# A change to a kernel

A Trainium2 kernel in Tile. Each change is traced through the code before it is run; then its result is given, and at the end why.

## The inputs

The reference program's inputs, by name, type and shape:

~~~text
x: float32 [64, 256, 256]
ctx_1024: float32 [64, 120, 256]
g_xattn: float32 [2]
g_ffn: float32 [2]
L0_xattn_Wq: float32 [1024, 256]
L0_xattn_Wk: float32 [1024, 256]
L0_xattn_Wv: float32 [1024, 256]
L0_xattn_Wo: float32 [256, 1024]
L0_xattn_bo: float32 [256]
L0_ffn_gate_w: float32 [256, 8]
L0_ffn_gate_b: float32 [8]
L0_ffn_expert_w: float32 [8, 256, 256]
L0_ffn_expert_b: float32 [8, 256]
L1_xattn_wq: float32 [256, 256]
L1_xattn_bq: float32 [256]
L1_xattn_wk: float32 [256, 256]
L1_xattn_bk: float32 [256]
L1_xattn_wv: float32 [256, 256]
L1_xattn_bv: float32 [256]
L1_xattn_wo: float32 [256, 256]
L1_xattn_bo: float32 [256]
L1_ffn_router_indices: int32 [512, 2]
L1_ffn_routing_weights: float32 [512, 8]
L1_ffn_gate_up_proj: float32 [8, 256, 512]
L1_ffn_gate_up_proj_bias: float32 [8, 512]
L1_ffn_down_proj: float32 [8, 256, 256]
L1_ffn_down_proj_bias: float32 [8, 256]
~~~

## The kernel

This version passes the check below.

~~~python
from contextlib import ExitStack
import concourse.bass as bass
import concourse.tile as tile
from concourse import mybir
from concourse.masks import make_identity
from concourse._compat import with_exitstack
F32 = mybir.dt.float32
I32 = mybir.dt.int32
AF = mybir.ActivationFunctionType
ALU = mybir.AluOpType
AX = mybir.AxisListType
P = 128
D = 256
NQ = 256
NK = 120
NB = 2
NT = NB * NQ // P
TOK = NB * NQ
CTX = NB * NK
H0, D0 = 16, 64
H1, D1 = 16, 16
NC0 = H0 * D0 // P
NE = 8
VW = 2 * D1
EPS = 1e-5
THRESHOLD = 0.1
ALPHA = 1.702
LIMIT = 7.0
@with_exitstack
def kernel_body(
    ctx: ExitStack,
    tc: tile.TileContext,
    x,
    ctxT,
    g,
    wqT0,
    wkT0,
    wvT0,
    woT0,
    bo0,
    gate_w,
    gate_b,
    expert_w,
    expert_b,
    wq1,
    bq1,
    wk1,
    bk1,
    wv1,
    bv1,
    wo1,
    bo1,
    ridx,
    rw,
    gu_w,
    gu_b,
    dn_w,
    dn_b,
    out,
    n_groups,
):
    nc = tc.nc
    PSUM = bass.MemoryType.PSUM
    const = ctx.enter_context(tc.tile_pool(name="const", bufs=1))
    wp = ctx.enter_context(tc.tile_pool(name="weights", bufs=1))
    xp = ctx.enter_context(tc.tile_pool(name="x", bufs=3))
    cp = ctx.enter_context(tc.tile_pool(name="ctx", bufs=3))
    lnp = ctx.enter_context(tc.tile_pool(name="ln", bufs=2))
    xnp = ctx.enter_context(tc.tile_pool(name="xn", bufs=1))
    t4 = ctx.enter_context(tc.tile_pool(name="t4", bufs=4))
    qp = ctx.enter_context(tc.tile_pool(name="q", bufs=2))
    kp = ctx.enter_context(tc.tile_pool(name="k", bufs=2))
    vp = ctx.enter_context(tc.tile_pool(name="v", bufs=2))
    exp_f = ctx.enter_context(tc.tile_pool(name="exp_f", bufs=4))
    exp_b = ctx.enter_context(tc.tile_pool(name="exp_b", bufs=4))
    atp = ctx.enter_context(tc.tile_pool(name="attnT", bufs=6))
    aop = ctx.enter_context(tc.tile_pool(name="ao", bufs=1))
    bdp = ctx.enter_context(tc.tile_pool(name="bd", bufs=2))
    sm = ctx.enter_context(tc.tile_pool(name="small", bufs=4))
    ps_s = ctx.enter_context(tc.tile_pool(name="ps_s", bufs=2, space=PSUM))
    ps_m = ctx.enter_context(tc.tile_pool(name="ps_m", bufs=4, space=PSUM))
    def mm_psum():
        return ps_m.tile([P, 512], F32, tag="mm", name="mm")
    def t_psum():
        return ps_m.tile([P, 512], F32, tag="mm", name="tp")
    xv = x.rearrange("(b p c) d -> p b (c d)", p=P, c=NQ // P)
    ov = out.rearrange("(b p c) d -> p b (c d)", p=P, c=NQ // P)
    ctxv = ctxT.rearrange("(k p) n -> p k n", p=P)
    def load_group(gi):
        xt = xp.tile([P, NT, D], F32, tag="x", name="xt")
        nc.sync.dma_start(
            out=xt.rearrange("p (b c) d -> p b (c d)", b=NB),
            in_=xv[:, gi * NB : (gi + 1) * NB, :],
        )
        ct = cp.tile([P, 2, CTX], F32, tag="ct", name="ct")
        nc.sync.dma_start(out=ct, in_=ctxv[:, :, gi * CTX : (gi + 1) * CTX])
        return xt, ct
    first = load_group(0)
    def weight(ap, name, k):
        n = ap.shape[-1]
        t = wp.tile([P, k, n], F32, tag=name, name=name)
        nc.sync.dma_start(out=t, in_=ap.rearrange("(k p) n -> p k n", p=P))
        return t
    def rows(ap, name):
        n = ap.shape[-1]
        t = const.tile([P, n], F32, tag=name, name=name)
        nc.sync.dma_start(out=t, in_=ap.partition_broadcast(P))
        return t
    def plain(ap, name, dtype=F32):
        t = const.tile(list(ap.shape), dtype, tag=name, name=name)
        nc.sync.dma_start(out=t, in_=ap)
        return t
    ident = const.tile([P, P], F32, tag="ident", name="ident")
    make_identity(nc, ident)
    mhalf = const.tile([P, NT], F32, tag="mhalf", name="mhalf")
    nc.gpsimd.memset(mhalf, -0.5)
    wk0_s = weight(wkT0, "wk0", 2)
    wv0_s = weight(wvT0, "wv0", 2)
    wq0_s = weight(wqT0, "wq0", 2)
    g_s = rows(g, "g")
    bo0_s = rows(bo0, "bo0")
    wo0_s = weight(woT0, "wo0", NC0)
    gw_s = weight(gate_w, "gw", 2)
    gb_s = rows(gate_b, "gb")
    ew_s = wp.tile([P, 2, NE, D], F32, tag="ew", name="ew")
    for k in range(2):
        nc.sync.dma_start(
            out=ew_s[:, k], in_=expert_w[:, k * P : (k + 1) * P, :].rearrange("e p n -> p e n")
        )
    def padded(ap, name):
        t = const.tile([P, ap.shape[-1]], F32, tag=name, name=name)
        nc.gpsimd.memset(t, 0.0)
        nc.sync.dma_start(out=t[: ap.shape[0], :], in_=ap)
        return t
    eb_s = padded(expert_b, "eb")
    wT = const.tile([P, TOK], F32, tag="wT", name="wT")
    nc.gpsimd.memset(wT, 0.0)
    wq1_s = weight(wq1, "wq1", 2)
    wk1_s = weight(wk1, "wk1", 2)
    wv1_s = weight(wv1, "wv1", 2)
    wo1_s = weight(wo1, "wo1", 2)
    bq1_s = plain(bq1, "bq1")
    bk1_s = plain(bk1, "bk1")
    bv1_s = rows(bv1, "bv1")
    bo1_s = rows(bo1, "bo1")
    tg = const.tile([P, 4], F32, tag="tg", name="tg")
    nc.scalar.activation(tg, g_s, AF.Tanh)
    tg_x0, tg_x1, tg_f0, tg_f1 = (tg[:, i : i + 1] for i in range(4))
    nc.vector.tensor_scalar(bo0_s, bo0_s, tg_x0, None, ALU.mult)
    nc.vector.tensor_scalar(bo1_s, bo1_s, tg_x1, None, ALU.mult)
    hmask8 = const.tile([P, 8], F32, tag="hmask8", name="hmask8")
    nc.gpsimd.memset(hmask8, 1.0)
    nc.gpsimd.affine_select(
        out=hmask8, in_=hmask8, compare_op=ALU.is_ge, fill=0.0,
        base=0, pattern=[[-D1, 8]], channel_multiplier=1,
    )
    nc.gpsimd.affine_select(
        out=hmask8, in_=hmask8, compare_op=ALU.is_ge, fill=0.0,
        base=D1 - 1, pattern=[[D1, 8]], channel_multiplier=-1,
    )
    hmask = const.tile([P, 4], F32, tag="hmask", name="hmask")
    nc.gpsimd.tensor_tensor(hmask, hmask8[:, :4], hmask8[:, 4:], ALU.add)
    vsp = []
    for i in range(2):
        t = const.tile([NK, NB, H1 // 2, 2 * VW], F32, tag=f"vsp{i}", name=f"vsp{i}")
        nc.gpsimd.memset(t, 0.0)
        vsp.append(t)
    def layernorm_T(xt):
        st = lnp.tile([P, NT, 6], F32, tag="st", name="st")
        mv = lnp.tile([P, NT, 2], F32, tag="mv", name="mv")
        for t in range(NT):
            nc.vector.bn_stats(out=st[:, t, :], in_=xt[:, t, :])
            nc.vector.bn_aggr(out=mv[:, t, :], in_=st[:, t, :])
        rstd = lnp.tile([P, NT], F32, tag="rstd", name="rstd")
        nc.gpsimd.tensor_scalar(rstd, mv[:, :, 1], EPS, None, ALU.add)
        nc.gpsimd.tensor_tensor(rstd, rstd, mhalf, ALU.pow)
        yield 0.5
        xn = xnp.tile([P, NT, D], F32, tag="xn", name="xn")
        for t in range(NT):
            nc.vector.tensor_scalar(
                xn[:, t, :], xt[:, t, :], mv[:, t, 0:1], rstd[:, t : t + 1],
                ALU.subtract, ALU.mult,
            )
        yield 0.5
        xnT = t4.tile([P, 2, TOK], F32, tag="t4", name="xnT")
        for k in range(2):
            tp = t_psum()
            for t in range(NT):
                nc.tensor.transpose(
                    tp[:, t * P : (t + 1) * P], xn[:, t, k * P : (k + 1) * P], ident
                )
            nc.scalar.copy(xnT[:, k, :], tp)
            yield 0.5
        return xnT
    def softmax(sp, scale, pool):
        sv = sp[:, :, : 4 * NK].rearrange("p j (c n) -> p j c n", n=NK)
        mx = sm.tile([P, 2, 4], F32, tag="mx", name="mx")
        nc.vector.tensor_reduce(mx, sv, AX.X, ALU.max)
        ex = pool.tile([P, 2, 4, NK], F32, tag="ex", name="ex")
        nc.vector.tensor_tensor(
            ex, sv, mx.unsqueeze(3).to_broadcast([P, 2, 4, NK]), ALU.subtract
        )
        nc.scalar.activation(ex, ex, AF.Exp, scale=scale)
        s = sm.tile([P, 2, 4], F32, tag="sum", name="sum")
        nc.vector.tensor_reduce(s, ex, AX.X, ALU.add)
        nc.vector.reciprocal(s, s)
        nc.gpsimd.tensor_tensor(
            ex, ex, s.unsqueeze(3).to_broadcast([P, 2, 4, NK]), ALU.mult
        )
        return ex
    def transposed(exs, c):
        tp = t_psum()
        for j in range(2):
            for t in range(2):
                o = (j * 2 + t) * P
                nc.tensor.transpose(tp[:NK, o : o + P], exs[t][:, j, c, :], ident)
        aT = atp.tile([NK, 2, NQ], F32, tag="aT", name="aT")
        nc.scalar.copy(aT.rearrange("p j n -> p (j n)"), tp[:NK, :])
        return aT
    def project_out(xt, ts, aoT, w, n, gate):
        ps = mm_psum()
        for i in range(2):
            for c in range(n):
                nc.tensor.matmul(
                    ps[:, i * D : (i + 1) * D],
                    lhsT=aoT[:, c, i * P : (i + 1) * P],
                    rhs=w[:, c, :],
                    start=(c == 0),
                    stop=(c == n - 1),
                )
            if n > 2 and i == 0:
                yield 0.43 * n
        xs = xt[:, ts : ts + 2, :].rearrange("p t d -> p (t d)")
        nc.vector.scalar_tensor_tensor(xs, ps, gate, xs, ALU.mult, ALU.add)
        yield 0.43 * n
    def add_bias(xt, gated_bias):
        nc.gpsimd.tensor_tensor(
            xt, xt, gated_bias.unsqueeze(1).to_broadcast([P, NT, D]), ALU.add
        )
    def context0(ct):
        kT = kp.tile([P, NC0, CTX], F32, tag="kT", name="kT", bufs=1)
        for c2 in range(NC0 // 2):
            ps = mm_psum()
            for i in range(2):
                c = c2 * 2 + i
                for k in range(2):
                    nc.tensor.matmul(
                        ps[:, i * CTX : (i + 1) * CTX],
                        lhsT=wk0_s[:, k, c * P : (c + 1) * P],
                        rhs=ct[:, k, :],
                        start=(k == 0),
                        stop=(k == 1),
                    )
            nc.scalar.copy(
                kT[:, c2 * 2 : c2 * 2 + 2, :].rearrange("p c n -> p (c n)"), ps[:, : 2 * CTX]
            )
            yield 1.6
        vs = []
        for b in range(NB):
            v = vp.tile([NK, H0 * D0], F32, tag="v0", name="v0")
            for n in range(2):
                ps = mm_psum()
                for k in range(2):
                    nc.tensor.matmul(
                        ps[:NK, :],
                        lhsT=ct[:, k, b * NK : (b + 1) * NK],
                        rhs=wv0_s[:, k, n * 512 : (n + 1) * 512],
                        start=(k == 0),
                        stop=(k == 1),
                    )
                nc.scalar.copy(v[:, n * 512 : (n + 1) * 512], ps[:NK, :])
                yield 1.7
            vs.append(v)
        return kT, vs
    def attention0(xt, xnT, kT, vs):
        nch = NC0 // 2
        def queries(b, hf):
            qT = qp.tile([P, nch, NQ], F32, tag="qT", name="qT")
            for c2 in range(nch // 2):
                ps = mm_psum()
                for i in range(2):
                    c = hf * nch + c2 * 2 + i
                    for k in range(2):
                        nc.tensor.matmul(
                            ps[:, i * NQ : (i + 1) * NQ],
                            lhsT=wq0_s[:, k, c * P : (c + 1) * P],
                            rhs=xnT[:, k, b * NQ : (b + 1) * NQ],
                            start=(k == 0),
                            stop=(k == 1),
                        )
                nc.scalar.copy(
                    qT[:, c2 * 2 : c2 * 2 + 2, :].rearrange("p c n -> p (c n)"), ps
                )
                yield 1.7
            return qT
        def scores(b, hf, qT):
            exs = []
            for t in range(2):
                sp = ps_s.tile([P, 2, 512], F32, tag="sp", name="sp")
                for ci in range(nch):
                    for j in range(2):
                        r = slice(j * D0, (j + 1) * D0)
                        nc.tensor.matmul(
                            sp[:, j, ci * NK : (ci + 1) * NK],
                            lhsT=qT[r, ci, t * P : (t + 1) * P],
                            rhs=kT[r, hf * nch + ci, b * NK : (b + 1) * NK],
                            start=True,
                            stop=True,
                        )
                exs.append(softmax(sp, D0**-0.5, exp_f))
                yield 0.9
            return exs
        def attend(b, hf, exs, aoT):
            for c2 in range(nch // 2):
                aTs = []
                for i in range(2):
                    aTs.append(transposed(exs, c2 * 2 + i))
                    yield 0.45
                ps = mm_psum()
                for i in range(2):
                    for j in range(2):
                        h = 2 * (hf * nch + c2 * 2 + i) + j
                        nc.tensor.matmul(
                            ps[j * D0 : (j + 1) * D0, i * NQ : (i + 1) * NQ],
                            lhsT=vs[b][:, h * D0 : (h + 1) * D0],
                            rhs=aTs[i][:, j, :],
                            start=True,
                            stop=True,
                        )
                c = hf * nch + c2 * 2
                nc.scalar.copy(
                    aoT[:, c : c + 2, :], ps.rearrange("p (i n) -> p i n", i=2)
                )
                yield 1.2
        def finish(b, hf, exs):
            yield from attend(b, hf, exs, aoT[b])
            if hf == 1:
                yield from project_out(xt, b * 2, aoT[b], wo0_s, NC0, tg_x0)
        add_bias(xt, bo0_s)
        aoT = {}
        before = None
        for b in range(NB):
            aoT[b] = aop.tile([P, NC0, NQ], F32, tag="ao0", name="ao0")
            for hf in range(2):
                qT = yield from queries(b, hf)
                exs = yield from scores(b, hf, qT)
                if before is not None:
                    yield from finish(*before)
                before = (b, hf, exs)
        yield from finish(*before)
    def add_weighted_bias(xt, w, bias):
        tp = t_psum()
        for t in range(NT):
            nc.tensor.transpose(tp[:NE, t * P : (t + 1) * P], w[:, t, :], ident)
        nc.scalar.copy(wT[:NE, :], tp[:NE, :])
        yield 0.5
        for tt in range(NT // 2):
            ps = mm_psum()
            for i in range(2):
                t = tt * 2 + i
                nc.tensor.matmul(
                    ps[:, i * D : (i + 1) * D],
                    lhsT=wT[:, t * P : (t + 1) * P],
                    rhs=bias,
                    start=True,
                    stop=True,
                )
            xs = xt[:, tt * 2 : tt * 2 + 2, :].rearrange("p t d -> p (t d)")
            nc.vector.tensor_tensor(xs, ps, xs, ALU.add)
            yield 0.9
    def ffn0(xt):
        xnT = yield from layernorm_T(xt)
        ps = mm_psum()
        for t in range(NT):
            for k in range(2):
                nc.tensor.matmul(
                    ps[:, t * NE : (t + 1) * NE],
                    lhsT=xnT[:, k, t * P : (t + 1) * P],
                    rhs=gw_s[:, k, :],
                    start=(k == 0),
                    stop=(k == 1),
                )
        full = [P, NT, NE]
        w = sm.tile(full, F32, tag="w", name="w")
        s = sm.tile([P, NT], F32, tag="ws", name="ws")
        z = sm.tile([P, NT], F32, tag="wz", name="wz")
        wide = s.unsqueeze(2).to_broadcast(full)
        nc.vector.tensor_tensor(
            w, ps[:, : NT * NE].rearrange("p (t e) -> p t e", t=NT),
            gb_s.unsqueeze(1).to_broadcast(full), ALU.add,
        )
        nc.vector.tensor_reduce(s, w, AX.X, ALU.max)
        nc.vector.tensor_tensor(w, w, wide, ALU.subtract)
        nc.scalar.activation(w, w, AF.Exp)
        yield 1.8
        nc.vector.tensor_reduce(s, w, AX.X, ALU.add)
        nc.vector.reciprocal(s, s)
        nc.vector.tensor_tensor(w, w, wide, ALU.mult)
        nc.vector.scalar_tensor_tensor(w, w, THRESHOLD, w, ALU.is_ge, ALU.mult)
        nc.vector.tensor_reduce(s, w, AX.X, ALU.add)
        nc.vector.tensor_scalar(z, s, 0.0, None, ALU.is_equal)
        nc.vector.tensor_tensor(s, s, z, ALU.add)
        nc.vector.reciprocal(s, s)
        nc.vector.tensor_tensor(w, w, wide, ALU.mult)
        nc.vector.tensor_scalar(w, w, tg_f0, None, ALU.mult)
        yield 1.0
        for t in range(NT):
            for e2 in range(NE // 2):
                ps = mm_psum()
                for k in range(2):
                    nc.tensor.matmul(
                        ps,
                        lhsT=xnT[:, k, t * P : (t + 1) * P],
                        rhs=ew_s[:, k, e2 * 2 : e2 * 2 + 2, :].rearrange("p e n -> p (e n)"),
                        start=(k == 0),
                        stop=(k == 1),
                    )
                for i in range(2):
                    e = e2 * 2 + i
                    nc.vector.scalar_tensor_tensor(
                        xt[:, t, :], ps[:, i * D : (i + 1) * D], w[:, t, e : e + 1],
                        xt[:, t, :], ALU.mult, ALU.add,
                    )
                yield 1.7
            if t == 0:
                yield from add_weighted_bias(xt, w, eb_s)
    def context1(ct, v):
        ps = mm_psum()
        for m in range(2):
            for k in range(2):
                nc.tensor.matmul(
                    ps[:, m * CTX : (m + 1) * CTX],
                    lhsT=wk1_s[:, k, m * P : (m + 1) * P],
                    rhs=ct[:, k, :],
                    start=(k == 0),
                    stop=(k == 1),
                )
        kT = kp.tile([P, 2, CTX], F32, tag="kT1", name="kT1", bufs=1)
        for m in range(2):
            nc.scalar.activation(
                kT[:, m, :], ps[:, m * CTX : (m + 1) * CTX], AF.Identity,
                bias=bk1_s[:, m : m + 1],
            )
        yield 1.6
        ps = mm_psum()
        for b in range(NB):
            for k in range(2):
                nc.tensor.matmul(
                    ps[:NK, b * D : (b + 1) * D],
                    lhsT=ct[:, k, b * NK : (b + 1) * NK],
                    rhs=wv1_s[:, k, :],
                    start=(k == 0),
                    stop=(k == 1),
                )
        pv = ps[:NK, :].rearrange("p (b r i d) -> p b r i d", b=NB, i=2, d=D1)
        bv = bv1_s[:NK, :].rearrange("p (r i d) -> p r i d", i=2, d=D1)
        for i in range(2):
            for b in range(NB):
                o = i * (VW + D1)
                nc.vector.tensor_tensor(
                    v[:, b, :, o : o + D1], pv[:, b, :, i, :], bv[:, :, i, :], ALU.add
                )
        yield 1.7
        return kT
    def attention1(xt, kT, v):
        xnT = yield from layernorm_T(xt)
        qT = t4.tile([P, 2, TOK], F32, tag="t4", name="qT1")
        for m in range(2):
            ps = mm_psum()
            for k in range(2):
                nc.tensor.matmul(
                    ps,
                    lhsT=wq1_s[:, k, m * P : (m + 1) * P],
                    rhs=xnT[:, k, :],
                    start=(k == 0),
                    stop=(k == 1),
                )
            nc.scalar.activation(qT[:, m, :], ps, AF.Identity, bias=bq1_s[:, m : m + 1])
            yield 1.7
        aoT = t4.tile([P, 2, TOK], F32, tag="t4", name="ao1")
        add_bias(xt, bo1_s)
        def scores(b, m):
            kbd = bdp.tile([P, 4, NK], F32, tag="kbd", name="kbd")
            nc.gpsimd.tensor_tensor(
                kbd,
                kT[:, m, b * NK : (b + 1) * NK].unsqueeze(1).to_broadcast([P, 4, NK]),
                hmask.unsqueeze(2).to_broadcast([P, 4, NK]),
                ALU.mult,
            )
            exs = []
            for t in range(2):
                o = b * NQ + t * P
                sp = ps_s.tile([P, 2, 512], F32, tag="sp", name="sp")
                for j in range(2):
                    r = slice(j * 64, (j + 1) * 64)
                    nc.tensor.matmul(
                        sp[:, j, : 4 * NK],
                        lhsT=qT[r, m, o : o + P],
                        rhs=kbd[r].rearrange("p h n -> p (h n)"),
                        start=True,
                        stop=True,
                    )
                exs.append(softmax(sp, D1**-0.5, exp_b))
                yield 0.8
            return exs
        def attend(b, m, exs):
            aTs = []
            for c in range(4):
                aTs.append(transposed(exs, c))
                yield 0.45
            ps = mm_psum()
            for c in (0, 2, 1, 3):
                for j in range(2):
                    r, i = j * 2 + c // 2, c % 2
                    nc.tensor.matmul(
                        ps[r * VW : (r + 1) * VW, :NQ],
                        lhsT=v[:, b, m * 4 + r, i * VW : (i + 1) * VW],
                        rhs=aTs[c][:, j, :],
                        start=(i == 0),
                        stop=(i == 1),
                    )
            nc.scalar.copy(aoT[:, m, b * NQ : (b + 1) * NQ], ps[:, :NQ])
            yield 1.2
        def finish(b, m, exs):
            yield from attend(b, m, exs)
            if m == 1:
                yield from project_out(
                    xt, b * 2, aoT[:, :, b * NQ : (b + 1) * NQ], wo1_s, 2, tg_x1
                )
        before = None
        for b in range(NB):
            for m in range(2):
                exs = yield from scores(b, m)
                if before is not None:
                    yield from finish(*before)
                before = (b, m, exs)
        yield from finish(*before)
    def ffn1(xt):
        shape = [P, NT, NE]
        idx = sm.tile([P, NT, 2], I32, tag="idx", name="idx", bufs=1)
        rws = sm.tile(shape, F32, tag="rws", name="rws", bufs=1)
        for b in range(NB):
            tb = slice(b * NQ, (b + 1) * NQ)
            nc.sync.dma_start(
                out=idx[:, b * 2 : b * 2 + 2, :], in_=ridx[tb, :].rearrange("(p c) k -> p c k", p=P)
            )
            nc.sync.dma_start(
                out=rws[:, b * 2 : b * 2 + 2, :], in_=rw[tb, :].rearrange("(p c) e -> p c e", p=P)
            )
        gub_s = plain(gu_b, "gub")
        dnb_s = padded(dn_b, "dnb")
        lane_i = sm.tile([P, NE], I32, tag="lane_i", name="lane_i", bufs=1)
        nc.gpsimd.iota(lane_i, pattern=[[1, NE]], base=0, channel_multiplier=0)
        lane = sm.tile([P, NE], F32, tag="lane", name="lane", bufs=1)
        nc.vector.tensor_copy(lane, lane_i)
        idxf = sm.tile([P, NT, 2], F32, tag="idxf", name="idxf", bufs=1)
        nc.vector.tensor_copy(idxf, idx)
        w = sm.tile(shape, F32, tag="w1", name="w1", bufs=1)
        hit = sm.tile(shape, F32, tag="hit", name="hit", bufs=1)
        for k, o in enumerate((w, hit)):
            nc.vector.tensor_tensor(
                o, lane.unsqueeze(1).to_broadcast(shape),
                idxf[:, :, k : k + 1].to_broadcast(shape), ALU.is_equal,
            )
        nc.vector.tensor_tensor(w, w, hit, ALU.add)
        nc.vector.tensor_tensor(w, w, rws, ALU.mult)
        nc.vector.tensor_scalar(w, w, tg_f1, None, ALU.mult)
        xnT = yield from layernorm_T(xt)
        yield from add_weighted_bias(xt, w, dnb_s)
        for e in range(NE):
            gu = exp_b.tile([P, 2, 2, D], F32, tag="ex", name="gu")
            nc.sync.dma_start(out=gu, in_=gu_w[e].rearrange("(k p) s n -> p k s n", p=P))
            dn = cp.tile([P, 2, D], F32, tag="ct", name="dn")
            nc.sync.dma_start(out=dn, in_=dn_w[e].rearrange("(k p) n -> p k n", p=P))
            hT = t4.tile([P, 2, TOK], F32, tag="t4", name="hT")
            for m in range(2):
                pss = []
                for s in range(2):
                    ps = mm_psum()
                    for k in range(2):
                        nc.tensor.matmul(
                            ps,
                            lhsT=gu[:, k, s, m * P : (m + 1) * P],
                            rhs=xnT[:, k, :],
                            start=(k == 0),
                            stop=(k == 1),
                        )
                    pss.append(ps)
                gate = atp.tile([P, TOK], F32, tag="aT", name="gate")
                up = atp.tile([P, TOK], F32, tag="aT", name="up")
                sig = atp.tile([P, TOK], F32, tag="aT", name="sig")
                nc.vector.tensor_scalar(
                    gate, pss[0], gub_s[:, e, 0, m : m + 1], LIMIT, ALU.add, ALU.min
                )
                nc.vector.tensor_scalar(
                    up, pss[1], gub_s[:, e, 1, m : m + 1], LIMIT, ALU.add, ALU.min
                )
                nc.vector.tensor_scalar(up, up, -LIMIT, 1.0, ALU.max, ALU.add)
                nc.scalar.activation(sig, gate, AF.Sigmoid, scale=ALPHA)
                nc.vector.tensor_tensor(gate, gate, sig, ALU.mult)
                nc.vector.tensor_tensor(hT[:, m, :], up, gate, ALU.mult)
                yield 3.4
            for tt in range(NT // 2):
                ps = mm_psum()
                for i in range(2):
                    t = tt * 2 + i
                    for m in range(2):
                        nc.tensor.matmul(
                            ps[:, i * D : (i + 1) * D],
                            lhsT=hT[:, m, t * P : (t + 1) * P],
                            rhs=dn[:, m, :],
                            start=(m == 0),
                            stop=(m == 1),
                        )
                for i in range(2):
                    t = tt * 2 + i
                    nc.vector.scalar_tensor_tensor(
                        xt[:, t, :], ps[:, i * D : (i + 1) * D], w[:, t, e : e + 1],
                        xt[:, t, :], ALU.mult, ALU.add,
                    )
                yield 1.7
    def front(xt, ct):
        xnT = yield from layernorm_T(xt)
        kT, vs = yield from context0(ct)
        yield from attention0(xt, xnT, kT, vs)
    def back(gi, xt, ct):
        kT = yield from context1(ct, vsp[gi % 2])
        yield from ffn0(xt)
        yield from attention1(xt, kT, vsp[gi % 2])
        if gi == 0:
            yield from ffn1(xt)
        nc.sync.dma_start(
            out=ov[:, gi * NB : (gi + 1) * NB, :],
            in_=xt.rearrange("p (b c) d -> p b (c d)", b=NB),
        )
    def together(*stages):
        live = [[0.0, i, g, total] for i, (g, total) in enumerate(stages)]
        while live:
            s = min(live)
            try:
                s[0] += next(s[2]) / s[3]
            except StopIteration:
                live.remove(s)
    FRONT, BACK, FIRST = 66.0, 63.0, 105.0
    loaded = {0: first}
    for gi in range(n_groups + 1):
        stages = []
        if gi + 1 < n_groups:
            loaded[gi + 1] = load_group(gi + 1)
        if gi > 0:
            stages.append((back(gi - 1, *loaded.pop(gi - 1)), FIRST if gi == 1 else BACK))
        if gi < n_groups:
            stages.append((front(*loaded[gi]), FRONT))
        together(*stages)
def _laid_out(i):
    import numpy as np
    c = np.ascontiguousarray
    a = {k: np.asarray(v) for k, v in i.items()}
    def columns(v):
        return c(v.reshape(-1, P).T)
    gu = a["L1_ffn_gate_up_proj"]
    gub = a["L1_ffn_gate_up_proj_bias"]
    return {
        "x": c(a["x"].reshape(-1, D)),
        "ctxT": c(a["ctx_1024"].reshape(-1, D).T),
        "g": np.concatenate([a["g_xattn"], a["g_ffn"]]),
        "wqT0": c(a["L0_xattn_Wq"].T),
        "wkT0": c(a["L0_xattn_Wk"].T),
        "wvT0": c(a["L0_xattn_Wv"].T),
        "woT0": c(a["L0_xattn_Wo"].T),
        "bo0": c(a["L0_xattn_bo"]),
        "gate_w": c(a["L0_ffn_gate_w"]),
        "gate_b": c(a["L0_ffn_gate_b"]),
        "expert_w": c(a["L0_ffn_expert_w"]),
        "expert_b": c(a["L0_ffn_expert_b"]),
        "wq1": c(a["L1_xattn_wq"]),
        "bq1": columns(a["L1_xattn_bq"]),
        "wk1": c(a["L1_xattn_wk"]),
        "bk1": columns(a["L1_xattn_bk"]),
        "wv1": c(a["L1_xattn_wv"]),
        "bv1": c(a["L1_xattn_bv"]),
        "wo1": c(a["L1_xattn_wo"]),
        "bo1": c(a["L1_xattn_bo"]),
        "ridx": c(a["L1_ffn_router_indices"]),
        "rw": c(a["L1_ffn_routing_weights"]),
        "gu_w": c(gu.reshape(NE, D, D, 2).transpose(0, 1, 3, 2)),
        "gu_b": c(gub.reshape(NE, 2, P, 2).transpose(2, 0, 3, 1)),
        "dn_w": c(a["L1_ffn_down_proj"]),
        "dn_b": c(a["L1_ffn_down_proj_bias"]),
    }
def _program(arrays, n_tokens, n_groups):
    import concourse.bacc as bacc
    nc = bacc.Bacc("TRN2", target_bir_lowering=False, num_devices=1)
    args = [
        nc.dram_tensor(f"in_{k}", v.shape, mybir.dt.from_np(v.dtype), kind="ExternalInput").ap()
        for k, v in arrays.items()
    ]
    args.append(nc.dram_tensor("out_x", (n_tokens, D), F32, kind="ExternalOutput").ap())
    with tile.TileContext(nc) as tc:
        kernel_body(tc, *args, n_groups=n_groups)
    return nc
def kernel(**inputs):
    from concourse.bass_utils import run_bass_kernel_spmd
    arrays = _laid_out(inputs)
    n = arrays["x"].shape[0]
    nc = _program(arrays, n, n // TOK)
    r = run_bass_kernel_spmd(nc, [{f"in_{k}": v for k, v in arrays.items()}], core_ids=[0])
    return r.results[0]["out_x"].reshape(n // NQ, NQ, D)
~~~

## The check

Each version is built for the chip and then run in the instruction-level simulator with its race detector on. The run must end, and the outputs must be finite and agree with the reference within bounds. A version can fail by a data race, a semaphore race, a deadlock, NaN or inf, wrong values, a read of memory that it has not written, or a refusal by the build. The simulator fills memory that was never written with NaN and refuses most reads of bytes that still belong to an earlier tile. Tile gives a tile its slot at its first write; tiles of one tag take their slots in the order in which the code first writes them, while other ready work may be reordered; a deadlock over slots is found when the kernel is built. The race detector takes semaphore waits and drains, with what follows from them, as order. Queue order serves between TensorE's matmuls and transposes, except in the row-tile case below; on another engine it does not order a compute instruction's write after an earlier compute instruction's read, whatever the distance. It also counts as data races, when nothing orders them, two engines on one PSUM bank and 32-partition quadrant, reads included; two matmuls from different row tiles of one tiling mode into one bank and quadrant; and two Pool instructions in which different Q7 cores both read or both write the same 16 partitions, the cores being counted from each operand's start partition. A wait on an engine's compute instruction covers its earlier compute instructions. Most reads of SBUF or PSUM bytes last written under another tensor's name are refused, padding included.

## Change 1, to the kernel above

~~~diff
--- before.py
+++ after.py
@@ -73,7 +73,7 @@
     vp = ctx.enter_context(tc.tile_pool(name="v", bufs=2))
     exp_f = ctx.enter_context(tc.tile_pool(name="exp_f", bufs=4))
     exp_b = ctx.enter_context(tc.tile_pool(name="exp_b", bufs=4))
-    atp = ctx.enter_context(tc.tile_pool(name="attnT", bufs=6))
+    atp = ctx.enter_context(tc.tile_pool(name="attnT", bufs=8))
     aop = ctx.enter_context(tc.tile_pool(name="ao", bufs=1))
     bdp = ctx.enter_context(tc.tile_pool(name="bd", bufs=2))
     sm = ctx.enter_context(tc.tile_pool(name="small", bufs=4))
@@ -158,8 +158,10 @@
         out=hmask8, in_=hmask8, compare_op=ALU.is_ge, fill=0.0,
         base=D1 - 1, pattern=[[D1, 8]], channel_multiplier=-1,
     )
-    hmask = const.tile([P, 4], F32, tag="hmask", name="hmask")
-    nc.gpsimd.tensor_tensor(hmask, hmask8[:, :4], hmask8[:, 4:], ALU.add)
+    hmask = const.tile([P, 2], F32, tag="hmask", name="hmask")
+    nc.gpsimd.tensor_tensor(hmask, hmask8[:, 0:2], hmask8[:, 2:4], ALU.add)
+    nc.gpsimd.tensor_tensor(hmask, hmask, hmask8[:, 4:6], ALU.add)
+    nc.gpsimd.tensor_tensor(hmask, hmask, hmask8[:, 6:8], ALU.add)
     vsp = []
     for i in range(2):
         t = const.tile([NK, NB, H1 // 2, 2 * VW], F32, tag=f"vsp{i}", name=f"vsp{i}")
@@ -208,6 +210,8 @@
             ex, ex, s.unsqueeze(3).to_broadcast([P, 2, 4, NK]), ALU.mult
         )
         return ex
+    def score_psum():
+        return [ps_s.tile([P, 2, 512], F32, tag="sp", name="sp") for _ in range(2)]
     def transposed(exs, c):
         tp = t_psum()
         for j in range(2):
@@ -294,44 +298,43 @@
                 yield 1.7
             return qT
         def scores(b, hf, qT):
-            exs = []
-            for t in range(2):
-                sp = ps_s.tile([P, 2, 512], F32, tag="sp", name="sp")
+            sps = score_psum()
+            for t in (1, 0):
                 for ci in range(nch):
                     for j in range(2):
                         r = slice(j * D0, (j + 1) * D0)
                         nc.tensor.matmul(
-                            sp[:, j, ci * NK : (ci + 1) * NK],
+                            sps[t][:, j, ci * NK : (ci + 1) * NK],
                             lhsT=qT[r, ci, t * P : (t + 1) * P],
                             rhs=kT[r, hf * nch + ci, b * NK : (b + 1) * NK],
                             start=True,
                             stop=True,
                         )
-                exs.append(softmax(sp, D0**-0.5, exp_f))
-                yield 0.9
+            exs = {t: softmax(sps[t], D0**-0.5, exp_f) for t in (1, 0)}
+            yield 1.8
             return exs
         def attend(b, hf, exs, aoT):
-            for c2 in range(nch // 2):
-                aTs = []
-                for i in range(2):
-                    aTs.append(transposed(exs, c2 * 2 + i))
-                    yield 0.45
-                ps = mm_psum()
-                for i in range(2):
-                    for j in range(2):
-                        h = 2 * (hf * nch + c2 * 2 + i) + j
-                        nc.tensor.matmul(
-                            ps[j * D0 : (j + 1) * D0, i * NQ : (i + 1) * NQ],
-                            lhsT=vs[b][:, h * D0 : (h + 1) * D0],
-                            rhs=aTs[i][:, j, :],
-                            start=True,
-                            stop=True,
-                        )
+            aTs = []
+            for c in range(nch):
+                aTs.append(transposed(exs, c))
+                yield 0.45
+            pss = [mm_psum() for _ in range(nch // 2)]
+            for c in reversed(range(nch)):
+                for j in range(2):
+                    h = 2 * (hf * nch + c) + j
+                    nc.tensor.matmul(
+                        pss[c // 2][j * D0 : (j + 1) * D0, c % 2 * NQ : (c % 2 + 1) * NQ],
+                        lhsT=vs[b][:, h * D0 : (h + 1) * D0],
+                        rhs=aTs[c][:, j, :],
+                        start=True,
+                        stop=True,
+                    )
+            for c2 in reversed(range(nch // 2)):
                 c = hf * nch + c2 * 2
                 nc.scalar.copy(
-                    aoT[:, c : c + 2, :], ps.rearrange("p (i n) -> p i n", i=2)
-                )
-                yield 1.2
+                    aoT[:, c : c + 2, :], pss[c2].rearrange("p (i n) -> p i n", i=2)
+                )
+            yield 2.2
         def finish(b, hf, exs):
             yield from attend(b, hf, exs, aoT[b])
             if hf == 1:
@@ -480,28 +483,29 @@
         aoT = t4.tile([P, 2, TOK], F32, tag="t4", name="ao1")
         add_bias(xt, bo1_s)
         def scores(b, m):
-            kbd = bdp.tile([P, 4, NK], F32, tag="kbd", name="kbd")
+            kbd = bdp.tile([P, 2, NK], F32, tag="kbd", name="kbd")
             nc.gpsimd.tensor_tensor(
                 kbd,
-                kT[:, m, b * NK : (b + 1) * NK].unsqueeze(1).to_broadcast([P, 4, NK]),
-                hmask.unsqueeze(2).to_broadcast([P, 4, NK]),
+                kT[:, m, b * NK : (b + 1) * NK].unsqueeze(1).to_broadcast([P, 2, NK]),
+                hmask.unsqueeze(2).to_broadcast([P, 2, NK]),
                 ALU.mult,
             )
-            exs = []
-            for t in range(2):
-                o = b * NQ + t * P
-                sp = ps_s.tile([P, 2, 512], F32, tag="sp", name="sp")
-                for j in range(2):
-                    r = slice(j * 64, (j + 1) * 64)
-                    nc.tensor.matmul(
-                        sp[:, j, : 4 * NK],
-                        lhsT=qT[r, m, o : o + P],
-                        rhs=kbd[r].rearrange("p h n -> p (h n)"),
-                        start=True,
-                        stop=True,
-                    )
-                exs.append(softmax(sp, D1**-0.5, exp_b))
-                yield 0.8
+            sps = score_psum()
+            for half in range(2):
+                for t in (1, 0):
+                    for j in range(2):
+                        i = (half + t) % 2
+                        r = slice((j * 2 + i) * VW, (j * 2 + i + 1) * VW)
+                        o = b * NQ + t * P
+                        nc.tensor.matmul(
+                            sps[t][:, j, i * 2 * NK : (i + 1) * 2 * NK],
+                            lhsT=qT[r, m, o : o + P],
+                            rhs=kbd[r].rearrange("p h n -> p (h n)"),
+                            start=True,
+                            stop=True,
+                        )
+            exs = {t: softmax(sps[t], D1**-0.5, exp_b) for t in (1, 0)}
+            yield 1.0
             return exs
         def attend(b, m, exs):
             aTs = []
@@ -509,15 +513,15 @@
                 aTs.append(transposed(exs, c))
                 yield 0.45
             ps = mm_psum()
-            for c in (0, 2, 1, 3):
+            for c in (3, 1, 2, 0):
                 for j in range(2):
                     r, i = j * 2 + c // 2, c % 2
                     nc.tensor.matmul(
                         ps[r * VW : (r + 1) * VW, :NQ],
                         lhsT=v[:, b, m * 4 + r, i * VW : (i + 1) * VW],
                         rhs=aTs[c][:, j, :],
-                        start=(i == 0),
-                        stop=(i == 1),
+                        start=(i == 1),
+                        stop=(i == 0),
                     )
             nc.scalar.copy(aoT[:, m, b * NQ : (b + 1) * NQ], ps[:, :NQ])
             yield 1.2
~~~

### Trace

1. The diff, hunk by hunk.
- `atp` (tag `aT`): bufs 6 to 8.
- `hmask`: `[P, 4]` becomes `[P, 2]`, built by three GpSimd adds from `hmask8`.
- `score_psum()`: two `ps_s` tiles of tag `sp`, each `[P, 2, 512]` fp32, two banks each.
- `attention0.scores`: both `sp` tiles are written in order t = 1, 0, then both softmaxes; one yield of 1.8.
- `attention0.attend`: four `aT` tiles first, two `mm` tiles `pss`, `c` reversed, two copies into `aoT`.
- `attention1.scores`: `kbd` becomes `[P, 2, NK]`; matmuls contract over 32 rows, with slice `r` and columns chosen by `i = (half + t) % 2`; one yield of 1.0.
- `attention1.attend`: order `(3, 1, 2, 0)`, `start=(i == 1)`, `stop=(i == 0)`.

2. Space. An `aT` slot holds 2 × 256 × 4 = 2048 B per partition, so two more slots add 4096 B. `kbd` shrinks from 1920 B to 960 B over two bufs, saving 1920 B. Net growth is about 2176 B. PSUM is unchanged: `ps_s` 2 × 2 banks plus `ps_m` 4 banks make 8. The growth is small and the full sum is skipped.

3. `hmask`. The two `affine_select` calls keep `hmask8[p, c]` where p − 16c ≥ 0 and 15 + 16c − p ≥ 0, so it is 1 where c = p // 16. The new sum gives `hmask[p, q]` = 1 where (p // 16) % 2 = q. For p = 40, c = 2 and q = 0; for p = 120, c = 7 and q = 1. All operands start at partition 0 and span 128, so each Q7 core stays on its own 16 partitions. Columns 0:2 are written by the first add before the second reads them, a dependency Tile tracks on the tile. The mask selects one head of each 32-row group.

4. Values in `attention1.scores`. The matmul `sps[t][:, j, i * 2 * NK : (i + 1) * 2 * NK]` uses rows `r` = (2j + i)·32 to (2j + i + 1)·32 and `kbd[r]` of width 2 × 120 = 240. Column block c = 2i + q holds the head at rows 64j + 32i + 16q, that is local head 4j + c. The old code placed head 4j + c at block c as well. For each t, `half` 0 and 1 give both values of i, so columns 0:240 and 240:480 of both banks are written before `sv = sp[:, :, : 4 * NK]` is read. Every matmul has `start=True, stop=True`, so the clearing of written-bits loses no sum. The values agree with the reference.

5. Do those matmuls collide in PSUM? The eight, in issue order:
- half 0, t 1, i 1: j 0 rows 32:64 to `sps[1]` bank 0, columns 240:480; j 1 rows 96:128 to bank 1.
- half 0, t 0, i 0: j 0 rows 0:32 to `sps[0]` bank 0, columns 0:240; j 1 rows 64:96 to bank 1.
- half 1, t 1, i 0: j 0 rows 0:32 to `sps[1]` bank 0, columns 0:240; j 1 rows 64:96 to bank 1.
- half 1, t 0, i 1: j 0 rows 32:64 to `sps[0]` bank 0, columns 240:480; j 1 rows 96:128 to bank 1.

Each output covers all 128 partitions, since `lhsT=qT[r, m, o : o + P]` has 128 columns. Matmul 1 (row tile 32) and matmul 5 (row tile 0) both write `sps[1]` bank 0 on all four quadrants, in the same 32-row tiling mode. The pairs 2/6, 3/7 and 4/8 are alike. The Trainium skill, page "PSUM — Partial Sum Buffer", states that different row tiles may not access one bank at the same time, that software must synchronise them, and that disjoint columns of one bank and quadrant still collide. The old code gave each of its two 64-row tiles its own bank, `sp[:, j, : 4 * NK]`.

6. Does anything order matmul 5 after matmul 1? The loop holds only `nc.tensor.matmul`; no yield lies inside it, and the softmaxes come after all eight. Tile gives two TensorE instructions on one tile queue order only, and the check does not accept queue order across row tiles. The three matmuls between them are spacing, not a wait. The waits available are these: matmul 1 waits on `kbd` (GpSimd), `qT` (ScalarE) and the release of an `sp` slot; matmul 3 waits on release of the other slot by an earlier softmax's VectorE subtract. That softmax reads scores written before matmul 1 and depends on nothing from matmuls 1 to 4. Other work scheduled between them from `front` could carry an order only through a chain from a TensorE instruction after matmul 1, through another engine, back to a TensorE wait before matmul 5. Matmuls 5 and 6 need nothing beyond what 1 and 2 had, so no printed line forces such a chain, and the pattern recurs for four pairs in each of four calls (b, m) per group. The pair is unordered: a PSUM bank conflict between row tiles.

7. Are rows 96:128 a legal tile position? The Trainium skill, page "TensorE: Matmul & The Clock Gate", lists 0, 32, 64 and 96, taken from the operands' start partitions, and `qT[r]` and `kbd[r]` share `r`. The operands are legal by that list; how the builder treats them is not printed.

8. `attention0.scores`. Row tile j (rows 0:64 or 64:128) still writes only bank j of its tile. Both slots of `sp` are taken without a yield between; their previous holders' softmaxes are already emitted in program order. Those need `ex` slots: `exp_f` has 4, two held by `before`, two for the current call, and the pair before that was freed by a `finish` already emitted. No cycle forms.

9. `attention0.attend`. With nch = 4, c = 3 writes `pss[1]` columns 256:512 with h = 2(4hf + 3) + j, and c = 0 writes `pss[0]` columns 0:256; both match the old `c2 * 2 + i` mapping. All contract over rows 0:120, one row tile, with single matmuls. Up to four `aT` tiles are live here and up to four in `attention1.attend` (three in `ffn1`, with no yield while held), against `bufs=8`. Tag `mm`: two `pss` are taken and read with no yield; across yields `back` holds none still unread and `project_out` holds one, within 4 slots. The slot counts suffice.

10. `attention1.attend`. c = 3 gives i = 1, r = 1, 3, start; c = 1 gives i = 1, r = 0, 2, start; c = 2 gives i = 0, r = 1, 3, accumulate; c = 0 gives i = 0, r = 0, 2. Each r is one 32-partition quadrant, so each start clears only its own quadrant and precedes its accumulation. The sums are right.

11. Weighing. Mask, values, slot counts and accumulation flags close in steps 3, 4, 8, 9 and 10. A refusal for space or for the tile at row 96 would come first but is not supported by the printed lines. The fault that stands is in steps 5 and 6: two 32-row tiles write one bank and quadrant of each `sps[t]` with only queue order between them, first met in `back(0)` at `scores(0, 0)`. The forecast is a data race.

Verdict before the run: it fails with a data race (chance of passing: 7 in 100).

### Result

The version failed with a data race.

~~~text
PsumBankConflict: PSUM bank conflict (core 0): PE WRITE(sp_1068) and the earlier PE WRITE(sp_1068) both use PSUM bank 0, partitions 0-31, and nothing orders them: the earlier instruction is PE instruction #429 and engine PE is only synchronized with PE instructions through #414. PSUM collision: two Tensor Engine matmuls from different row tiles (stationary operands at SBUF partitions 32 and 0, tiling mode 32x128) write the same PSUM bank quadrant (partitions 0-127 and 0-127) without ordering. The PE array runs different row tiles of one tiling mode concurrently; on trn2 this is NRT error 1004 (PSUM_COLLISION) at 4 or more fp32 columns per matmul and silently wrong sums at 1-2 columns.
Prior Instruction I-1069 :  PE Matmult out=[dt.float32@sp_1068_set+240:[[1024, 128], [1, 240]]] in=[dt.float32@kbd_1065_set+7680:[[240, 32], [1, 240]], dt.float32@qT1_1026_set+32896:[[1024, 32], [1, 128]]] start_tensor_calc=True stop_tensor_calc=True tile_size=(32, 128) tile_position=(32, 0) 
Current Instruction I-1073 :  PE Matmult out=[dt.float32@sp_1068_set:[[1024, 128], [1, 240]]] in=[dt.float32@kbd_1065_set:[[240, 32], [1, 240]], dt.float32@qT1_1026_set+128:[[1024, 32], [1, 128]]] start_tensor_calc=True stop_tensor_calc=True tile_size=(32, 128) tile_position=(0, 0) 
~~~

## Trying a fix

Steps 5 and 6 found this: I-1069 is matmul 1 (row tile 32, column 240) and I-1073 matmul 5 (row tile 0), both in bank 0 of sp_1068; PE is synchronized only through #414, before #429. A repair must give each row tile its own bank.

~~~diff
--- before.py
+++ after.py
@@ -499,5 +499,5 @@
                         o = b * NQ + t * P
                         nc.tensor.matmul(
-                            sps[t][:, j, i * 2 * NK : (i + 1) * 2 * NK],
+                            sps[i][:, j, t * 2 * NK : (t + 1) * 2 * NK],
                             lhsT=qT[r, m, o : o + P],
                             rhs=kbd[r].rearrange("p h n -> p (h n)"),
@@ -511,5 +511,6 @@
             aTs = []
             for c in range(4):
-                aTs.append(transposed(exs, c))
+                ex = exs[c // 2]
+                aTs.append(transposed([ex[:, :, t * 2 : t * 2 + 2, :] for t in range(2)], c % 2))
                 yield 0.45
             ps = mm_psum()
~~~

Row tile (j, i) now writes only bank j of `sps[i]`, for both t, so four row tiles use four banks. Both tiles are still filled in columns 0:480, and softmax works per block of NK. Block 2t + q of `exs[c // 2]` holds head c at q = c % 2, which `transposed` now picks. Slots and space stay as they were. The remaining risks are slicing a sliced tile and a second fault hidden in the reordered `attend` code; both look small. Chance of passing: 90 in 100.

The patched version passed the check.

The pass confirms that four banks for four row tiles remove the conflict, that `attend` reads the regrouped blocks rightly, and that the change hides no second fault from the check; the patched version was not run on a chip. It cures the fault without adding a wait. The try said that a repair must give each row tile its own bank; that was too strict, since a real wait between the two row tiles' matmuls would also have ordered them. The first softmax, on `sps[1]`, now needs matmuls 7 and 8, where it needed 5 and 6 before. No other place needs mending.

## Why change 1 failed

The rule that decides is in the message and on the Trainium skill's page "PSUM — Partial Sum Buffer": different row tiles of one tiling mode must not write one bank and quadrant unsynchronised, even at disjoint columns. Before the change these lines were safe because the bank followed `j` and so did the 64-row tile.

At 240 columns a chip would likely raise error 1004 wherever the two overlap (not run).

The trace in hindsight. Steps 5 and 6 decided it, and both hold. The first run settles the doubts of steps 2 and 7: the build accepted the space and the row tile at partition 96, which step 7 had left to unprinted builder behaviour. The build also found no slot deadlock, as steps 8 and 9 argued. The patched version keeps the mask of step 3 and the order and flags of step 10, and its outputs agree with the reference. The placement of scores in step 4 was not run to the end, since the patched version places them by `t`.

To carry over. When a change shortens a matmul's contraction to fewer rows or regroups its outputs over banks, list for each PSUM bank the start partitions of the operands of every matmul that writes it. Two row tiles of one tiling mode that write one bank and quadrant must be moved apart, by bank or by quadrant, put on one row tile, or ordered by a real wait or an explicit drain; disjoint columns and interleaved issue order do not suffice.
